# A change to a kernel

A Trainium2 kernel in raw Bass. Each change is traced through the code before it is run; then its result is given, and at the end why.

## The kernel

This version passes the check below. Parts that the changes do not touch are left out, as marked.

~~~python
from contextlib import ExitStack
import concourse.bass as bass
from concourse import mybir
F32 = mybir.dt.float32
F32R = mybir.dt.float32r
I32 = mybir.dt.int32
ACT = mybir.ActivationFunctionType
ALU = mybir.AluOpType
AX = mybir.AxisListType
P = 128
EPS = 1e-5
GATE_FLOOR = 0.25
def adaln_block(nc, x, w1, w2t, b2, mask, u1, v1, u2, v2, b1_main, b1_tail, b2f, ct, wmod, out):
    NB, TOK, D = x.shape
    FB = D // P
    TT = TOK // P
    R = u1.shape[1]
    RB = R // P
    INTER = u2.shape[0]
    IB = -(-INTER // P)
    HALF = 512
    NH = D // HALF
    width = [min(P, INTER - P * i) for i in range(IB)]
    assert width[-1] == P // 2 and TOK == HALF and IB % 2 == 0 and NB % 2 == 0 and RB == 2
    def band_cols(s):
        return max(0, P * (s - 1)), min(D, P * (s + 2))
    off_band = []
    for s in range(FB):
        lo_c, hi_c = band_cols(s)
        for a, e in ((0, lo_c), (hi_c, D)):
            while a < e:
                off_band.append((s, a, min(a + HALF, e)))
                a = min(a + HALF, e)
    SCALE1, BETA1, GA, SCALE2, BETA2 = 0, FB, 2 * FB, 3 * FB, 4 * FB
    NCOL = 4 * FB + RB
    x_tiles = x.rearrange("b (n p) d -> b p n d", p=P)
    out_tiles = out.rearrange("b (n p) d -> b n p d", p=P)
    x2_dram = nc.dram_tensor("x2_dram", [NB, TOK, D], F32, kind="Internal").ap()
    x2_store = x2_dram.rearrange("b (n p) d -> b p n d", p=P)
# ... lines 40 to 45 stand in the diff
        def buf(scope, name, shape, dt=F32):
            return scope.enter_context(nc.sbuf_tensor(name, shape, dt))
        bank = ctx.enter_context(nc.psum_tensor("bank", [P, 8, HALF], F32))
        b1_sb = buf(ctx, "b1_sb", [P, IB, 2])
        p01 = ctx.enter_context(ExitStack())
        attn_hi = buf(p01, "attn_hi", [P, FB, D], F32R)
        with ExitStack() as staging:
            masked = buf(staging, "masked", [P, FB, D])
        off_junk = masked[:, 0, 0:HALF]
        attn_lo = buf(p01, "attn_lo", [P, FB, D], F32R)
# ... lines 56 to 58 left out
        with ExitStack() as p0:
            w1_sb = buf(p0, "w1_sb", [P, FB, D])
            w2t_sb = buf(p0, "w2t_sb", [P, FB, D])
            mask_sb = buf(p0, "mask_sb", [P, FB, D])
            wm_sb = buf(p0, "wm_sb", [P, 2, FB, HALF])
            x0 = buf(p0, "x0", [P, TT, D])
        with ExitStack() as p1:
            xs = buf(p1, "xs", [P, TT, D])
            h1_hi = buf(p1, "h1_hi", [P, FB, TOK], F32R)
            h1_lo = buf(p1, "h1_lo", [P, FB, TOK], F32R)
            xr = buf(p1, "xr", [P, TT, D])
            nrm = buf(p1, "nrm", [P, TT, D])
# ... lines 71 to 75 left out
            pt_st = buf(p1, "pt_st", [P, 2, RB, TOK], F32R)
            beta_rows = pt_st[0:NB, 1].bitcast(F32)
            mod_rows = pt_st[:, 0].bitcast(F32)
            ident = buf(p1, "ident", [P, P])
            table = buf(p1, "table", [P, NB, NCOL])
            b2_sb = buf(p1, "b2_sb", [P, FB])
            minus_half = buf(p1, "minus_half", [P, TT])
            tick = buf(p1, "tick", [P, 1])
            off_any = buf(p1, "off_any", [P, len(off_band)])
            off_max = buf(p1, "off_max", [P, 1])
# ... lines 86 to 91 stand in the diff
            gate_big = buf(p1, "gate_big", [P, 4, NB])
            gb_feat = buf(p1, "gb_feat", [P, FB, NB])
            gb_rows = buf(p1, "gb_rows", [FB * NB, P])
            bn1 = buf(p1, "bn1", [P, TT, 2, 6])
            bn2 = buf(p1, "bn2", [P, TT, 2, 6])
            mv1 = buf(p1, "mv1", [P, TT, 2])
            mv2 = buf(p1, "mv2", [P, TT, 2])
            ve1 = buf(p1, "ve1", [P, TT])
            ve2 = buf(p1, "ve2", [P, TT])
            rstd1 = buf(p1, "rstd1", [P, TT])
            rstd2 = buf(p1, "rstd2", [P, TT])
# ... lines 103 to 105 left out
            now2 = buf(p1, "now2", [P, FB + RB])
            eps = buf(p1, "eps", [P, TT])
        p01.close()
        p2 = ctx
        v1_hi = buf(p2, "v1_hi", [P, RB, 2 * INTER], F32R)
        v1_lo = buf(p2, "v1_lo", [P, RB, 2 * INTER], F32R)
        with ExitStack() as p2a:
            raw = buf(p2a, "raw", [P, 3, RB * HALF])
        x2t = buf(p2, "x2t", [P, TT, D])
        pt = buf(p2, "pt", [P, 2, 2, RB, TOK], F32R)
        u2_hi = buf(p2, "u2_hi", [P, IB, R], F32R)
        u2_lo = buf(p2, "u2_lo", [P, IB, R], F32R)
        v2_hi = buf(p2, "v2_hi", [P, RB, D], F32R)
        v2_lo = buf(p2, "v2_lo", [P, RB, D], F32R)
        act = buf(p2, "act", [P, 2, TOK])
        act_hi = buf(p2, "act_hi", [P, 4, TOK], F32R)
# ... lines 122 to 130 stand in the diff
        wm_in = [sem(f"wm_in{i}") for i in range(3)]
        consts_made = sem("consts_made")
        zero_made = sem("zero_made")
        c_ready = sem("c_ready")
        dve_step = sem("dve_step")
        off_known = sem("off_known")
        flag_known = sem("flag_known")
        attn_mm = sem("attn_mm")
        masked_ready = sem("masked_ready")
# ... lines 140 to 145 left out
        mod_mm = sem("mod_mm")
# ... lines 147 to 153 left out
        gb_ready = sem("gb_ready")
        gb_out = sem("gb_out")
# ... lines 156 to 190 left out
        pt_out = sem("pt_out")
        raw_in = [sem(f"raw_in{i}") for i in range(3)]
        w_hi_ready = sem("w_hi_ready")
        w_ready = sem("w_ready")
        pt_in = [sem("pt_in0"), sem("pt_in1")]
        gate_done = sem("gate_done")
        up_done = sem("up_done")
        silu_done = sem("silu_done")
        act_done = sem("act_done")
        act_hi_ready = sem("act_hi_ready")
        act_lo_ready = sem("act_lo_ready")
        z_step = sem("z_step")
# ... lines 203 to 212 stand in the diff
        NCHUNK = wmod.shape[1] // HALF
        wm_view = wmod.rearrange("(k p) n -> p k n", p=P)
        SA, CA, GA_KIND, SB, CB, GB_KIND = range(6)
        KINDS = [CA, SA, GA_KIND, CB, SB, GB_KIND]
        WM_PLACE = [0, 1] * (NCHUNK // 2 - 1) + [2, 2]
        def chunk_cols(q):
            return slice(KINDS[q // 2] * D + q % 2 * HALF, KINDS[q // 2] * D + (q % 2 + 1) * HALF)
        late_chunk = xs[:].rearrange("p n d -> p (n d)").rearrange("p (k c) -> p k c", k=FB)
        def wm_chunk(q):
# ... lines 222 to 225 left out
        def at_start(b, early=True):
            return isinstance(b, int) and b == 0 and early
        def turn1(b):
            return 0 if isinstance(b, int) and b == 0 else b * 16 - 8
        def turn2(b):
            return b * 16 + (8 if isinstance(b, int) and b == NB - 1 else 16)
        UP = INTER + width[-1]
        GROUPS = [(a, min(a + HALF, INTER)) for a in range(0, INTER, HALF)]
        v1_view = v1.rearrange("(k p) f -> p k f", p=P)
        v2_view = v2.rearrange("(k p) f -> p k f", p=P)
        pieces = []
        piece_of = {}
        for q, (a, e) in enumerate(GROUPS):
            for name, base, at in (("gate", 0, 0), ("up", INTER, UP)):
# ... lines 240 to 242 left out
                pieces.append([(v1_view[:, :, base + f:base + l], P, RB, l - f, RB * (f - a),
                                v1_hi[:, :, at + to:at + to + l - f], v1_lo[:, :, at + to:at + to + l - f])
                               for f, l, to in spans])
                piece_of[name, q] = len(pieces)
            full, rest = (e - a) // P, (e - a) % P
            i0 = a // P
            parts = [(u2[a:a + full * P, :].rearrange("(i p) r -> p i r", p=P), P, full, R, 0,
                      u2_hi[:, i0:i0 + full, :], u2_lo[:, i0:i0 + full, :])]
            if rest:
                parts.append((u2[a + full * P:e, :].rearrange("(i p) r -> p i r", i=1), rest, 1, R, full * R,
                              u2_hi[0:rest, i0 + full:i0 + full + 1, :],
# ... lines 254 to 262 stand in the diff
            return raw[0:rows, slot, off:off + blocks * n].rearrange("p (k n) -> p k n", k=blocks)
        raw_count = []
        seen = [0, 0, 0]
        for m, parts in enumerate(pieces):
# ... lines 267 to 272 stand in the diff
            sp.dma_start(c_sb[:], ct.rearrange("(k p) b -> p k b", p=P)).then_inc(const_in, 16)
            sp.dma_start(b2_sb[:], b2[:, :]).then_inc(const_in, 16)
            sp.dma_start(b1_sb[:, 0:IB - 1, :], b1_main[:, :, :]).then_inc(const_in, 16)
            sp.dma_start(b1_sb[0:width[-1], IB - 1:IB, :], b1_tail[:, :, :]).then_inc(const_in, 16)
            for k in range(FB):
                rows = slice(k * P, (k + 1) * P)
                sp.dma_start(w1_sb[:, k, :], w1[rows, :]).then_inc(w_in[k], 16)
                sp.dma_start(w2t_sb[:, k, :], w2t[rows, :]).then_inc(w_in[k], 16)
            sp.dma_start(x0[:], x_tiles[0]).then_inc(x0_in, 16)
            for half in range(2):
                k = slice(half * FB // 2, (half + 1) * FB // 2)
                sp.dma_start(mask_sb[:, k, :], mask.rearrange("(k p) t -> p k t", p=P)[:, k, :])\
                    .then_inc(mask_in[half], 16)
            def wm_load(q):
                if before(q):
                    sp.wait_ge(mod_mm, before(q)[-1] + 1)
# ... lines 289 to 298 left out
            def raw_load(m):
                if m >= 3:
                    sp.wait_ge(w_ready, m - 2)
                for part in pieces[m]:
                    sp.dma_start(raw_part(m % 3, part), part[0]).then_inc(raw_in[m % 3], 16)
            def iteration(b, has_y, has_prev, has_load, chunks=(), weights=False):
                if weights:
                    wm_load(NCHUNK - 1)
                if has_y:
# ... lines 308 to 311 left out
                    for half in range(2):
                        n = slice(half * TT // 2, (half + 1) * TT // 2)
                        sp.dma_start(xr[:, n, :], x_tiles[b, :, n, :]).then_inc(xr_in[half], 16)
                for q in chunks:
                    if q == NCHUNK - 2:
# ... lines 317 to 326 left out
                if has_y:
                    sp.wait_ge(x2_ready, b * 8 + 4)
                    sp.dma_start(x2_store[b, :, 0:TT // 2, :], xr[:, 0:TT // 2, :]).then_inc(x2_out, 16)
                if has_prev:
                    sp.wait_ge(pt_lo_ready, b * 2)
                    sp.dma_start(pt_dram[b - 1], pt_st[:].bitcast(F32)).then_inc(pt_out, 16)
                if has_y:
                    sp.wait_ge(n2_ready, b * 4 + 4)
                    sp.dma_start(x2_store[b, :, TT // 2:TT, :], xr[:, TT // 2:TT, :]).then_inc(x2_out, 16)
            iteration(0, True, False, True, (6, 7, 8, 9))
            with sp.Fori(1, NB - 2) as b:
# ... lines 338 to 343 stand in the diff
                    sp.wait_ge(x2_out, 32 * NB)
                    sp.dma_start(pt[:, 1].bitcast(F32), pt_dram[1]).then_inc(pt_in[1], 16)
            sp.wait_ge(pt_lo_ready, 2 * NB)
            sp.dma_start(pt_dram[NB - 1], pt_st[:].bitcast(F32)).then_inc(pt_out, 16)
# ... lines 348 to 358 stand in the diff
            def batch(b, q, last):
# ... lines 360 to 368 stand in the diff
                    if not last:
                        sp.wait_ge(out_stored, b * 64 + 16 * n + 16)
                        tile_in(b + 1, n)
            for n in range(TT):
                tile_in(0, n)
            batch(0, 0, False)
            with sp.Fori(1, NB // 2) as i:
                batch(i * 2 - 1, 1, False)
                batch(i * 2, 0, False)
# ... lines 378 to 380 left out
        def _(pe):
# ... lines 382 to 390 left out
            for k in range(FB):
                pe.wait_ge(w_in[k], 32)
                for s in BAND_ORDER:
                    a, e = band_cols(s)
                    last = nc.tensor.matmul(bank[:, s, 0:e - a], w1_sb[:, k, s * P:(s + 1) * P], w2t_sb[:, k, a:e],
# ... lines 396 to 400 left out
            with nc.tensor.If(dense != 0):
                pe.wait_ge(masked_ready, FB)
                for n, (s, a, e) in enumerate(off_band):
                    if n >= 2:
                        pe.wait_ge(dn_masked, n - 1)
                    attn_product(bank[:, n % 2, 0:e - a], s, a, e).then_inc(dn_mm, 1)
            def mod_product(q, rows_bank):
# ... lines 408 to 410 left out
                for k in range(FB):
                    j = k % 4
                    last = nc.tensor.matmul(bank[32 * j:32 * j + 32, rows_bank, :], c_pad[:, k, :],
                                            wm_chunk(q)[:, k, :], start=(k < 4), stop=(k >= 4),
                                            skip_group_check=True)
                last.then_inc(mod_mm, 1)
            def mod_turn(q, turn_bank):
# ... lines 418 to 420 left out
                for j in range(4):
                    cols = slice(j * P, (j + 1) * P)
                    last = nc.tensor.transpose(bank[:, turn_bank, cols], mod_rows[:, q % 2, cols], ident[:])
# ... lines 424 to 437 left out
            def turn(number, k, src=nrm):
                if not (isinstance(number, int) and number < 2):
                    pe.wait_ge(lo_ready, number - 1)
                for n in range(TT):
                    last = nc.tensor.transpose(bank[:, 2 + k % 2, n * P:(n + 1) * P],
# ... lines 443 to 457 left out
            def attn_shift(s, a, e, start, stop):
                h = a // HALF
                return shift_product(0, bank[0:NB, 4 + h, a - h * HALF:e - h * HALF], attn_hi[:, s, a:e],
                                     attn_lo[:, s, a:e], s, start, stop)
            def by_bank(parts):
                return [(s, max(a, h * HALF), min(e, (h + 1) * HALF)) for h in range(NH) for s, a, e in parts
                        if max(a, h * HALF) < min(e, (h + 1) * HALF)]
# ... lines 465 to 467 left out
            for h in range(NH):
                of_bank = [part for part in near if part[1] // HALF == h]
                for part in of_bank[:-1]:
                    attn_shift(*part, part == of_bank[0], False)
            with nc.tensor.If(dense != 0):
                pe.wait_ge(dn_lo, len(off_band))
                for part in by_bank(off_band):
                    attn_shift(*part, False, False)
            for h in range(NH):
                part = [part for part in near if part[1] // HALF == h][-1]
                last = attn_shift(*part, False, True)
            last.then_inc(beta_mm, 1)
            def beta2_product():
                pe.wait_ge(sh_lo_ready, 2)
                pe.wait_ge(u1_ready, 1)
                for k in range(FB):
                    last = shift_product(1, bank[0:NB, 6, 0:R], u1_hi[:, k, :], u1_lo[:, k, :], k,
                                         k == 0, k == FB - 1)
                last.then_inc(beta_mm, 1)
            def beta_turn(v, turn_bank, blocks):
                pe.wait_ge(beta_rows_ready, v + 1)
                for t in range(blocks):
                    last = nc.tensor.transpose(bank[:, turn_bank, t * NB:(t + 1) * NB],
                                               beta_rows[:, t // 4, t % 4 * P:(t % 4 + 1) * P], ident[0:NB, 0:NB])
                last.then_inc(beta_turned, 1)
            def y(b, t):
# ... lines 494 to 499 left out
                acc = bank[:, t % 2, :]
                cols = slice(t * P, (t + 1) * P)
                for s in near[:-1]:
                    three(acc, attn_hi[:, s, cols], attn_lo[:, s, cols], h1_hi[:, s, :], h1_lo[:, s, :],
                          s == near[0], False)
                with nc.tensor.If(dense != 0):
                    pe.wait_ge(lo_ready, first + FB)
                    for s in far:
                        three(acc, attn_hi[:, s, cols], attn_lo[:, s, cols], h1_hi[:, s, :], h1_lo[:, s, :],
                              False, False)
                s = near[-1]
                three(acc, attn_hi[:, s, cols], attn_lo[:, s, cols], h1_hi[:, s, :], h1_lo[:, s, :],
                      False, True).then_inc(y_done, 1)
            def turn_back(b, k):
# ... lines 514 to 520 left out
                for j in range(4):
                    last = nc.tensor.transpose(bank[:, 4 + k % 2, j * P:(j + 1) * P],
                                               g[:, 4 * (k % 2) + j, n * P:(n + 1) * P], ident[:])
                last.then_inc(back_done, 1)
            def p_product(b, k):
# ... lines 526 to 528 left out
                for r in range(RB):
                    cols = slice(r * P, (r + 1) * P)
                    last = three(bank[:, 6 + r, :], u1_hi[:, k, cols], u1_lo[:, k, cols],
# ... lines 532 to 534 left out
            def iteration(b, has_y, has_prev, has_next):
                for t in range(FB):
# ... lines 537 to 562 left out
                    elif at_start(b - 1, t == 6):
                        beta_turn(1, 7, RB)
                    if has_y and not has_next:
                        if t == FB - 2:
                            mod_product(11, 4)
                        elif t == FB - 1:
                            mod_turn(11, 5)
                            pe.wait_ge(mod_read, NCHUNK)
# ... lines 571 to 607 left out
            def h_part(q, i, acc, name, v_hi, v_lo):
                if i % 4 == 0 or i == IB - 1:
                    pe.wait_ge(w_ready, piece_of[name, i // 4])
                for r in range(RB):
                    last = three(acc, v_hi[:, r], v_lo[:, r], pt[:, q, 0, r, :], pt[:, q, 1, r, :],
                                 r == 0, r == RB - 1)
                return last
            def gate_product(b, q, i):
                cols = slice(i * P, i * P + P)
                h_waits(b, q, i)
                h_part(q, i, bank[:, i % 2, :], "gate", v1_hi[:, :, cols], v1_lo[:, :, cols]).then_inc(gate_done, 1)
            def up_product(b, q, i):
                cols = slice(UP + i * P, UP + i * P + P)
                h_part(q, i, bank[:, 2 + i % 2, :], "up", v1_hi[:, :, cols], v1_lo[:, :, cols]).then_inc(up_done, 1)
            def h_product(b, q, i):
# ... lines 623 to 625 left out
                else:
                    h_waits(b, q, i)
                    cols = slice(i * P, i * P + P)
                    h_part(q, i, bank[:, i % 2, :], "up", v1_hi[:, :, cols], v1_lo[:, :, cols]).then_inc(gate_done, 1)
            def z_product(b, q, i):
                pe.wait_ge(act_lo_ready, b * IB + i + 1)
                if i % 4 == 0:
                    pe.wait_ge(w_ready, piece_of["u2", i // 4])
                if at_start(b, i == 0):
                    pe.wait_ge(gb_ready, 1)
                elif i == 0:
                    pe.wait_ge(z_lo_ready, b * 2)
                w = width[i]
                slot = (q * IB + i) % 4
                for r in range(RB):
                    cols = slice(r * P, (r + 1) * P)
                    last = three(bank[:, 4 + r, :], u2_hi[0:w, i, cols], u2_lo[0:w, i, cols],
                                 act_hi[0:w, slot, :], act_lo[0:w, slot, :], i == 0, i == IB - 1)
# ... lines 644 to 656 stand in the diff
                                     v2_hi[:, r, cols], v2_lo[:, r, cols], r == 0, r == RB - 1)
                    last.then_inc(o_mm, 1)
            def batch(b, q, last):
                for i in range(2, IB):
                    h_product(b, q, i)
                    z_product(b, q, i - 2)
                if not last:
                    gate_product(b + 1, 1 - q, 0)
                z_product(b, q, IB - 2)
# ... lines 666 to 671 left out
            pe.wait_ge(mod_placed, NCHUNK)
            nc.tensor.transpose(bank[0:FB * NB, 4, 0:P], gb_feat[:].rearrange("p k b -> p (k b)"),
# ... lines 674 to 692 left out
        def _(ae):
            ae.wait_ge(const_in, 64)
            ae.wait_ge(zero_made, 1)
            nc.scalar.activation(c_pad[:, :, 0:NB], c_sb[:], ACT.Silu).then_inc(c_ready, 1)
            for n, s in enumerate(BAND_ORDER):
                a, e = band_cols(s)
                ae.wait_ge(masked_ready, n + 1)
                nc.scalar.activation(attn_hi[:, s, a:e], masked[:, s, a:e],
                                     ACT.Copy).then_inc(attn_hi_ready, 1)
            ae.wait_ge(flag_known, 1)
            dense = nc.scalar.value_load(dense_flag[0:1, 0:1].bitcast(I32))
            with nc.scalar.If(dense != 0):
                for n, (s, a, e) in enumerate(off_band):
                    ae.wait_ge(dn_masked, n + 1)
                    nc.scalar.activation(attn_hi[:, s, a:e], masked[:, s, a:e],
                                         ACT.Copy).then_inc(dn_hi, 1)
            def shift_hi(v):
                ae.wait_ge(mod_placed, (4, 10)[v])
                nc.scalar.activation(sh_hi[:, v], sh[:, v], ACT.Copy).then_inc(sh_hi_ready, 1)
            def hi(number, k, h_hi, scale):
                ae.wait_ge(turned, number + k + 1)
                nc.scalar.activation(h_hi[:, k, :], bank[:, 2 + k % 2, :], ACT.Copy,
                                     scale=scale[:, k:k + 1]).then_inc(hi_ready, 1)
            def gelu(b, t):
                ae.wait_ge(y_done, b * 8 + t + 1)
                nc.scalar.activation(g[:, t, :], bank[:, t % 2, :], ACT.Gelu,
                                     bias=now_beta[:, t:t + 1]).then_inc(gelu_done, 1)
            def load_now1(b):
                if not at_start(b):
                    ae.wait_ge(lo_ready, turn1(b - 1) + FB)
                    ae.wait_ge(y_done, b * 8)
                nc.scalar.activation(now1[:], table[:, b, SCALE1:SCALE1 + FB], ACT.Copy).then_inc(now1_ready, 1)
                ae.wait_ge(now1_ready, b + 1)
            def iteration(b, has_y, has_prev, has_next):
                def load_ga():
                    nc.scalar.activation(now_ga[:], table[:, b, GA:GA + FB], ACT.Copy).then_inc(now_ga_ready, 1)
                if has_y:
                    if not has_prev:
                        ae.wait_ge(table_ready, 1)
                    else:
                        ae.wait_ge(back_done, b * 8)
                    nc.scalar.activation(now_beta[:], table[:, b, BETA1:BETA1 + FB],
                                         ACT.Copy).then_inc(now_beta_ready, 1)
                    if has_prev:
                        load_ga()
                    ae.wait_ge(now_beta_ready, b + 1)
                for t in range(FB):
                    if has_y:
                        gelu(b, t)
                    if has_y and not has_prev and t == 3:
                        ae.wait_ge(mod_placed, 6)
                        load_ga()
                    if has_prev and 3 <= t <= 6:
                        if t == 3:
                            ae.wait_ge(mod_placed, 8)
                            if not at_start(b - 1):
                                ae.wait_ge(pt_lo_ready, b * 2 - 2)
                            cols = FB if at_start(b - 1) else FB + RB
                            nc.scalar.activation(now2[:, 0:cols], table[:, b - 1, SCALE2:SCALE2 + cols],
                                                 ACT.Copy).then_inc(now2_ready, 1)
                            ae.wait_ge(now2_ready, b)
# ... lines 754 to 765 left out
                for step in range(FB + T1_LAG):
                    if has_next and step >= T1_LAG:
                        hi(turn1(b + 1), step - T1_LAG, h1_hi, now1)
                    if has_prev and step == FB:
                        ae.wait_ge(p_done, b)
                        if at_start(b - 1):
                            ae.wait_ge(table_ready, 2)
                            nc.scalar.activation(now2[:, FB:FB + RB], table[:, 0, BETA2:BETA2 + RB],
                                                 ACT.Copy).then_inc(now_beta2_ready, 1)
                            ae.wait_ge(now_beta2_ready, 1)
                        else:
                            ae.wait_ge(pt_out, b * 16 - 16)
                        for r in range(RB):
                            nc.scalar.activation(pt_st[:, 0, r, :], bank[:, 6 + r, :], ACT.Identity,
                                                 bias=now2[:, FB + r:FB + r + 1]).then_inc(pt_hi_ready, 1)
            def weight_hi(m):
                if m == 0:
                    ae.wait_ge(y_done, FB * NB)
                    ae.wait_ge(mod_mm, NCHUNK)
                if m == piece_of["u2", 0] - 1:
                    ae.wait_ge(x2_out, 32 * NB)
                    ae.wait_ge(turned, 2 * FB * NB)
# ... lines 788 to 795 stand in the diff
            EARLY = (2, 5)
            ae.wait_ge(mod_placed, 2)
            load_now1(0)
            for k in range(FB):
                hi(0, k, h1_hi, now1)
            shift_hi(0)
            iteration(0, True, False, True)
            iteration(1, True, True, True)
            with ae.Fori(2, NB - 1) as b:
# ... lines 805 to 807 left out
            def silu(b, q, i):
                w = width[i]
                ae.wait_ge(gate_done, b * IB + i + 1)
                if not at_start(b, i < 2):
                    ae.wait_ge(act_lo_ready, b * IB + i - 1)
                nc.scalar.activation(act[0:w, i % 2, :], bank[0:w, i % 2, :], ACT.Silu,
                                     bias=b1_sb[0:w, i, 0:1]).then_inc(silu_done, 1)
            def act_hi_part(b, q, i):
                w = width[i]
                slot = (q * IB + i) % 4
                ae.wait_ge(act_done, b * IB + i + 1)
# ... lines 819 to 828 stand in the diff
                if not last:
                    silu(b + 1, 1 - q, 0)
                ae.wait_ge(z_step, b * IB + IB)
                if not at_start(b):
                    ae.wait_ge(o_mm, b * 8)
                for r in range(RB):
                    nc.scalar.activation(z_hi[:, r, :], bank[:, 4 + r, :], ACT.Copy).then_inc(z_hi_ready, 1)
            silu(0, 0, 0)
            batch(0, 0, False)
            with ae.Fori(1, NB // 2) as i:
# ... lines 839 to 842 left out
        def _(dve):
# ... lines 844 to 848 left out
            def stats1(b, halves):
                for m in halves:
# ... lines 851 to 855 left out
                    n, h = m // NH, m % NH
                    nc.vector.bn_stats(bn1[:, n, h, :], src[:, n, h * HALF:(h + 1) * HALF]).then_inc(bn_done, 1)
# ... lines 858 to 862 left out
            def normalise(src, mv, rstd, ready, dst=nrm):
                for n in range(TT):
                    nc.vector.tensor_scalar(dst[:, n, :], src[:, n, :], mv[:, n, 0:1], rstd[:, n:n + 1],
                                            ALU.subtract, ALU.mult).then_inc(ready, 1)
            stats1(0, range(TT * NH))
            for n in range(TT):
# ... lines 869 to 871 left out
            for n, (s, a, e) in enumerate(off_band):
# ... lines 873 to 876 left out
            def mask_product(src_bank, s, a, e, ready):
                nc.vector.tensor_tensor(masked[:, s, a:e], bank[:, src_bank, 0:e - a], mask_sb[:, s, a:e],
                                        ALU.mult).then_inc(ready, 1)
            def attn_rest(s, a, e, ready):
                nc.vector.tensor_tensor(attn_lo[:, s, a:e], masked[:, s, a:e], attn_hi[:, s, a:e],
                                        ALU.subtract).then_inc(ready, 1)
            for n, s in enumerate(BAND_ORDER):
                dve.wait_ge(attn_mm, n + 1)
                mask_product(s, s, *band_cols(s), masked_ready)
            for n, s in enumerate(BAND_ORDER):
# ... lines 887 to 890 left out
            with nc.vector.If(dense != 0):
                dve.wait_ge(attn_lo_ready, FB)
                for n, (s, a, e) in enumerate(off_band):
# ... lines 894 to 897 left out
            def clamp_gate(dst):
                v = mod_sum[:]
                nc.vector.tensor_scalar(gate_sign[:], v, 0.0, 2.0, ALU.is_ge, ALU.mult)
                link(nc.vector.scalar_tensor_tensor(gate_size[:], v, -1.0, v, ALU.mult, ALU.max))
                link(nc.vector.tensor_scalar(gate_big[:], gate_size[:], GATE_FLOOR, None, ALU.max))
                return nc.vector.scalar_tensor_tensor(dst, gate_sign[:], -1.0, gate_big[:], ALU.add, ALU.mult)
            def mod_copy(q, rows_bank):
                dve.wait_ge(mod_mm, q + 1)
                if q >= 2:
                    dve.wait_ge(mod_turned, q - 1)
                nc.vector.tensor_copy(mod_rows[:, q % 2, :], bank[:, rows_bank, :]).then_inc(mod_rows_ready, 1)
            def mod_place(q, turn_bank):
                kind, j0 = KINDS[q // 2], q % 2 * 4
# ... lines 911 to 913 left out
                parts = bank[:, turn_bank, :].rearrange("p (k j c) -> p k c j", k=4, j=4)[:, :, 0:NB, :]
                nc.vector.tensor_reduce(mod_sum[:], parts, AX.X, ALU.add).then_inc(mod_read, 1)
                dve.wait_ge(mod_read, q + 1)
                if kind in (SA, SB):
                    last = nc.vector.tensor_copy(sh[:, kind // 3, j0:j0 + 4, :], mod_sum[:])
                elif kind in (CA, CB):
                    base = {CA: SCALE1, CB: SCALE2}[kind] + j0
                    last = nc.vector.tensor_scalar(table[:, :, base:base + 4].rearrange("p b j -> p j b"), mod_sum[:],
                                                   1.0, None, ALU.add)
                elif kind == GA_KIND:
# ... lines 924 to 932 left out
            def shift_lo(v):
                dve.wait_ge(sh_hi_ready, v + 1)
                nc.vector.tensor_tensor(sh_lo[:, v], sh[:, v], sh_hi[:, v], ALU.subtract).then_inc(sh_lo_ready, 1)
            def beta2_rows():
                dve.wait_ge(beta_mm, 2)
                nc.vector.tensor_copy(beta_rows[:, 0, 0:R], bank[0:NB, 6, 0:R]).then_inc(beta_rows_ready, 1)
            def beta2_place():
                dve.wait_ge(beta_turned, 2)
                nc.vector.tensor_copy(table[:, :, BETA2:BETA2 + RB].rearrange("p b r -> p r b"),
                                      bank[:, 7, 0:RB * NB].rearrange("p (r b) -> p r b", r=RB))\
                    .then_inc(table_ready, 1)
            mod_pair(0)
            def lo(number, k, h_hi, h_lo, scale):
                dve.wait_ge(hi_ready, number + k + 1)
                nc.vector.scalar_tensor_tensor(h_lo[:, k, :], bank[:, 2 + k % 2, :], scale[:, k:k + 1],
                                               h_hi[:, k, :], ALU.mult, ALU.subtract).then_inc(lo_ready, 1)
            def iteration(b, has_y, has_prev, has_next):
                if at_start(b):
                    mod_pair(4)
                if has_prev:
                    dve.wait_ge(rstd2_ready, b)
                    dve.wait_ge(turned, turn2(NB - 1) if isinstance(b, int) and b == NB else turn1(b) + FB)
                    normalise(xr, mv2, rstd2, n2_ready)
                if has_y and not has_next:
                    dve.wait_ge(pt_out, b * 16 - 16)
# ... lines 958 to 962 left out
                for part, halves in enumerate(((0, 1, 2), (3, 4), (5, 6), (7,), ())):
                    if has_y and not has_next and part == 4:
# ... lines 965 to 968 left out
                    if has_next and part == 3:
                        for n in range(TT):
                            aggregate(bn1, mv1, n, b * 16 + 16 if n == 0 else None, mv1_ready)
                    if has_prev and part < 4:
                        for k in (2 * part, 2 * part + 1):
                            lo(turn2(b - 1), k, h2_hi, h2_lo, now2)
                    if at_start(b - 1, part == 0):
                        mod_place(8, 4)
                        mod_place(9, 5)
                    elif at_start(b - 1, part == 1):
                        shift_lo(1)
                    elif at_start(b - 1, part == 2):
                        beta2_rows()
                    elif at_start(b - 1, part == 3):
# ... lines 983 to 987 left out
                for step in range(FB + T1_LAG):
                    k = step - BACK_LAG
                    if has_y and 0 <= k < FB:
                        n, h = k // NH, k % NH
# ... lines 992 to 994 left out
                        half = xr[:, n, h * HALF:(h + 1) * HALF]
                        nc.vector.tensor_tensor(half, bank[:, 4 + h, :], half, ALU.add).then_inc(x2_ready, 1)
                    if has_next and step >= T1_LAG:
                        lo(turn1(b + 1), step - T1_LAG, h1_hi, h1_lo, now1)
                    if has_y and 0 <= k < FB:
                        dve.wait_ge(x2_ready, b * 8 + k + 1)
                        nc.vector.bn_stats(bn2[:, n, h, :], half).then_inc(bn_done, 1)
# ... lines 1002 to 1004 left out
                    if has_prev and step == FB:
                        for r in range(RB):
                            dve.wait_ge(pt_hi_ready, b * 2 - 1 + r)
                            nc.vector.scalar_tensor_tensor(pt_st[:, 1, r, :], bank[:, 6 + r, :],
                                                           now2[:, FB + r:FB + r + 1], pt_st[:, 0, r, :],
                                                           ALU.add, ALU.subtract).then_inc(pt_lo_ready, 1)
# ... lines 1011 to 1027 left out
            nc.vector.tensor_copy(beta_rows, bank[0:NB, 4:4 + NH, :]).then_inc(beta_rows_ready, 1)
            dve.wait_ge(beta_turned, 1)
            nc.vector.tensor_tensor(table[:, :, BETA1:BETA1 + FB].rearrange("p b t -> p t b"),
                                    bank[:, 2, 0:FB * NB].rearrange("p (t b) -> p t b", t=FB),
                                    b2_sb[:].unsqueeze(2).to_broadcast([P, FB, NB]), ALU.add).then_inc(table_ready, 1)
            iteration(0, True, False, True)
            iteration(1, True, True, True)
            with dve.Fori(2, NB - 1) as b:
                iteration(b, True, True, True)
            iteration(NB - 1, True, True, False)
# ... lines 1038 to 1043 stand in the diff
                    up = bank[0:w, 2 + i % 2, :]
                    dve.wait_ge(up_done, b * (IB - 1) + i + 1)
                else:
                    up = bank[P - w:P, i % 2, :]
                    dve.wait_ge(gate_done, b * IB + i + 1)
                dve.wait_ge(silu_done, b * IB + i + 1)
                nc.vector.scalar_tensor_tensor(act[0:w, i % 2, :], up, b1_sb[0:w, i, 1:2],
                                               act[0:w, i % 2, :], ALU.add, ALU.mult).then_inc(act_done, 1)
            def act_lo_part(b, q, i):
                w = width[i]
                slot = (q * IB + i) % 4
                dve.wait_ge(act_hi_ready, b * IB + i + 1)
                nc.vector.tensor_tensor(act_lo[0:w, slot, :], act[0:w, i % 2, :], act_hi[0:w, slot, :],
                                        ALU.subtract).then_inc(act_lo_ready, 1)
            def batch(b, q, last):
                for i in range(2, IB):
                    multiply(b, q, i)
                    act_lo_part(b, q, i - 1)
                act_lo_part(b, q, IB - 1)
                for r in range(RB):
                    dve.wait_ge(z_hi_ready, b * 2 + r + 1)
                    nc.vector.tensor_tensor(z_lo[:, r, :], bank[:, 4 + r, :], z_hi[:, r, :],
# ... lines 1066 to 1088 stand in the diff
                        act_lo_part(b + 1, 1 - q, 0)
            multiply(0, 0, 0)
            multiply(0, 0, 1)
            act_lo_part(0, 0, 0)
            batch(0, 0, False)
            with dve.Fori(1, NB // 2) as i:
                batch(i * 2 - 1, 1, False)
                batch(i * 2, 0, False)
            batch(NB - 1, 1, True)
        @block.gpsimd
        def _(pool):
            nc.gpsimd.memset(c_pad[:], 0.0).then_inc(zero_made, 1)
# ... lines 1101 to 1106 left out
            def rstd(mv, ve, dst, mv_ready, count, ve_count, ready):
                pool.wait_ge(mv_ready, count)
                nc.gpsimd.tensor_tensor(ve[:], mv[:, :, 1], eps[:], ALU.add).then_inc(ve_ready, 1)
                pool.wait_ge(ve_ready, ve_count)
                nc.gpsimd.tensor_tensor(dst[:], ve[:], minus_half[:], ALU.pow).then_inc(ready, 1)
            def gate(b, t):
# ... lines 1113 to 1115 left out
                nc.gpsimd.tensor_tensor(g[:, t, :], g[:, t, :], now_ga[:, t:t + 1].to_broadcast([P, TOK]),
                                        ALU.mult).then_inc(g_ready, 1)
# ... lines 1118 to 1127 left out
            nc.gpsimd.tensor_tensor(u1_lo[:], u1_raw, u1_hi[:], ALU.subtract).then_inc(u1_ready, 1)
            def weight_lo(m):
                for n, part in enumerate(pieces[m]):
                    pool.wait_ge(w_hi_ready, sum(len(p) for p in pieces[:m]) + n + 1)
                    last = nc.gpsimd.tensor_tensor(part[6], raw_part(m % 3, part), part[5], ALU.subtract)
                last.then_inc(w_ready, 1)
# ... lines 1134 to 1138 left out
                    rstd(mv1, ve1, rstd1, mv1_ready, b * 4 + 8, b * 2 + 2, rstd1_ready)
                for t in range(before, FB):
                    gate(b, t)
                if not has_next:
                    weight_lo(0)
                rstd(mv2, ve2, rstd2, mv2_ready, b * 4 + 4, b * 2 + 3 if has_next else b * 2 + 2, rstd2_ready)
            iteration(0, True)
            with pool.Fori(1, NB - 1) as b:
                iteration(b, True)
# ... lines 1148 to 1163 stand in the diff
    import concourse.bacc as bacc
    from concourse.bass_utils import run_bass_kernel_spmd as run
    def get(name):
        return np.asarray(inputs["L0_" + name])
    b1 = get("ffn_b1").reshape(2, -1)
    inter = b1.shape[1]
    whole = inter // P * P
    assert whole < inter
    laid = {
# ... lines 1173 to 1183 left out
        "b2f": get("ffn_b2").reshape(1, -1),
# ... lines 1185 to 1189 left out
    for name in _NAMES:
        a = np.ascontiguousarray(laid[name])
        arrays[f"in_{name}"] = a
        args.append(nc.dram_tensor(f"in_{name}", a.shape, mybir.dt.from_np(a.dtype), kind="ExternalInput").ap())
    out = nc.dram_tensor("out", laid["x"].shape, F32, kind="ExternalOutput").ap()
# ... lines 1195 to 1197 left out
~~~

## The check

Each version is built for the chip and then run in the instruction-level simulator with its race detector on. The run must end, and the outputs must be finite and agree with the reference within bounds. A version can fail by a data race, a semaphore race, a deadlock, NaN or inf, wrong values, a read of memory that it has not written, or a refusal by the build. The simulator fills memory that was never written with NaN and refuses most reads of bytes that still belong to an earlier tile.

## Change 1, to the kernel above

~~~diff
--- before.py
+++ after.py
@@ -40,6 +40,7 @@
     x2_tiles = x2_dram.rearrange("b (n p) d -> b n p d", p=P)
     pt_dram = nc.dram_tensor("pt_dram", [NB, P, 2, RB, TOK], F32, kind="Internal").ap()
     gb_dram = nc.dram_tensor("gb_dram", [NB, 1, D], F32, kind="Internal").ap()
+    gbb2_dram = nc.dram_tensor("gbb2_dram", [NB, 1, D], F32, kind="Internal").ap()
     with ExitStack() as ctx:
         def sem(name):
             return ctx.enter_context(nc.semaphore(name))
@@ -86,6 +87,8 @@
             dense_flag = buf(p1, "dense_flag", [P, 1])
             c_sb = buf(p1, "c_sb", [P, FB, NB])
             c_pad = buf(p1, "c_pad", [P, FB, 32])
+            b2f_rows = c_pad[0:FB * NB].rearrange("p k c -> p (k c)")[:, 0:P]
+            gbb2_rows = b2f_rows
             mod_sum = buf(p1, "mod_sum", [P, 4, NB])
             gate_sign = buf(p1, "gate_sign", [P, 4, NB])
             gate_size = buf(p1, "gate_size", [P, 4, NB])
@@ -122,9 +125,9 @@
         act_lo = buf(p2, "act_lo", [P, 4, TOK], F32R)
         z_hi = buf(p2, "z_hi", [P, RB, TOK], F32R)
         z_lo = buf(p2, "z_lo", [P, RB, TOK], F32R)
-        ffn = buf(p2, "ffn", [P, 3, HALF])
+        v2g = buf(p2, "v2g", [P, RB, D])
         gb_bc = buf(p2, "gb_bc", [P, D])
-        b2f_bc = buf(p2, "b2f_bc", [P, D])
+        gbb2_bc = buf(p2, "gbb2_bc", [P, D])
         const_in = sem("const_in")
         w_in = [sem(f"w_in{k}") for k in range(FB)]
         mask_in = [sem("mask_in0"), sem("mask_in1")]
@@ -203,10 +206,15 @@
         z_hi_ready = sem("z_hi_ready")
         z_lo_ready = sem("z_lo_ready")
         o_mm = sem("o_mm")
-        ffn_sum = sem("ffn_sum")
-        ffn_ready = sem("ffn_ready")
+        v2_in = sem("v2_in")
+        v2_gated = sem("v2_gated")
+        v2_hi_ready = sem("v2_hi_ready")
+        v2_lo_ready = sem("v2_lo_ready")
+        x2_biased = sem("x2_biased")
         out_ready = sem("out_ready")
         b2f_in = sem("b2f_in")
+        gbb2_ready = sem("gbb2_ready")
+        gbb2_in = sem("gbb2_in")
         gb_in = sem("gb_in")
         x2t_in = [sem(f"x2t_in{n}") for n in range(TT)]
         out_stored = sem("out_stored")
@@ -254,9 +262,6 @@
                               u2_lo[0:rest, i0 + full:i0 + full + 1, :]))
             pieces.append(parts)
             piece_of["u2", q] = len(pieces)
-        for h in range(NH):
-            pieces.append([(v2_view[:, :, h * HALF:(h + 1) * HALF], P, RB, HALF, 0,
-                            v2_hi[:, :, h * HALF:(h + 1) * HALF], v2_lo[:, :, h * HALF:(h + 1) * HALF])])
         PIECES = len(pieces)
         def raw_part(slot, part):
             _, rows, blocks, n, off, _, _ = part
@@ -267,6 +272,8 @@
             seen[m % 3] += 16 * len(parts)
             raw_count.append(seen[m % 3])
         BAND_ORDER = [6, 7] + list(range(6))
+        V2_PARTS = [(r, slice(h * HALF, (h + 1) * HALF)) for r in range(RB) for h in range(NH)]
+        V2_FROM = 16
         block = ctx.enter_context(nc.Block())
         @block.sync
         def _(sp):
@@ -338,6 +345,10 @@
                 iteration(b, True, True, True)
             iteration(NB - 2, True, True, False, (10,))
             iteration(NB - 1, True, True, False, (), True)
+            sp.wait_ge(mod_mm, NCHUNK)
+            for k in range(FB):
+                sp.dma_start(b2f_rows[k * NB:(k + 1) * NB, :],
+                             b2f[:, k * P:(k + 1) * P].broadcast_to([NB, P])).then_inc(b2f_in, 16)
             for m in range(3, 7):
                 raw_load(m)
                 if m == 4:
@@ -348,11 +359,23 @@
             sp.wait_ge(gb_ready, 1)
             for k in range(FB):
                 sp.dma_start(gb_dram[:, 0, k * P:(k + 1) * P], gb_rows[k * NB:(k + 1) * NB, :]).then_inc(gb_out, 16)
+            sp.wait_ge(gbb2_ready, 1)
+            for k in range(FB):
+                sp.dma_start(gbb2_dram[:, 0, k * P:(k + 1) * P],
+                             gbb2_rows[k * NB:(k + 1) * NB, :]).then_inc(gb_out, 16)
             for m in range(7, PIECES):
                 raw_load(m)
             sp.wait_ge(pt_out, 16 * NB)
-            sp.wait_ge(gb_out, 16 * FB)
-            sp.dma_start(b2f_bc[:], b2f[:, :].broadcast_to([P, D])).then_inc(b2f_in, 16)
+            sp.wait_ge(gb_out, 2 * 16 * FB)
+            def gates_in(b):
+                if not at_start(b):
+                    sp.wait_ge(v2_lo_ready, b * 4)
+                sp.dma_start(v2g[:], v2_view).then_inc(v2_in, 16)
+                sp.dma_start(gb_bc[:], gb_dram[b].broadcast_to([P, D])).then_inc(gb_in, 16)
+                if not at_start(b):
+                    sp.wait_ge(x2_biased, b * 8)
+                sp.dma_start(gbb2_bc[:], gbb2_dram[b].broadcast_to([P, D])).then_inc(gbb2_in, 16)
+            gates_in(0)
             sp.wait_ge(w_ready, PIECES)
             def tile_in(b, n):
                 sp.dma_start(x2t[:, n, :], x2_tiles[b, n]).then_inc(x2t_in[n], 16)
@@ -360,9 +383,8 @@
                 if not last and not at_start(b):
                     sp.wait_ge(gate_done, b * IB)
                     sp.dma_start(pt[:, 1 - q].bitcast(F32), pt_dram[b + 1]).then_inc(pt_in[1 - q], 16)
-                if not at_start(b):
-                    sp.wait_ge(ffn_ready, b * 8)
-                sp.dma_start(gb_bc[:], gb_dram[b].broadcast_to([P, D])).then_inc(gb_in, 16)
+                if not last:
+                    gates_in(b + 1)
                 for n in range(TT):
                     sp.wait_ge(out_ready, b * 8 + 2 * n + 2)
                     sp.dma_start(out_tiles[b, n], x2t[:, n, :]).then_inc(out_stored, 16)
@@ -644,13 +666,13 @@
                 last.then_inc(z_step, 1)
             def out_product(b):
                 pe.wait_ge(z_lo_ready, b * 2 + 2)
-                pe.wait_ge(w_ready, PIECES)
+                pe.wait_ge(v2_lo_ready, b * 4 + 4)
                 if at_start(b):
                     pe.wait_ge(pt_lo_ready, 2 * NB)
                 for m in range(TT * NH):
                     n, h = m // NH, m % NH
                     if not at_start(b, m < 2):
-                        pe.wait_ge(ffn_sum, b * 8 + max(m - 1, 0))
+                        pe.wait_ge(out_ready, b * 8 + max(m - 1, 0))
                     toks, cols = slice(n * P, (n + 1) * P), slice(h * HALF, (h + 1) * HALF)
                     for r in range(RB):
                         last = three(bank[:, 6 + m % 2, :], z_hi[:, r, toks], z_lo[:, r, toks],
@@ -788,8 +810,6 @@
                     ae.wait_ge(back_done, FB * NB)
                 if m == piece_of["u2", len(GROUPS) - 1] - 1:
                     ae.wait_ge(p_done, NB)
-                if m == PIECES - NH:
-                    ae.wait_ge(pt_out, 16 * NB)
                 ae.wait_ge(raw_in[m % 3], raw_count[m])
                 for part in pieces[m]:
                     nc.scalar.activation(part[5], raw_part(m % 3, part), ACT.Copy).then_inc(w_hi_ready, 1)
@@ -819,10 +839,18 @@
                 if not at_start(b, i < 4):
                     ae.wait_ge(z_step, b * IB + max(i - 3, 0))
                 nc.scalar.activation(act_hi[0:w, slot, :], act[0:w, i % 2, :], ACT.Copy).then_inc(act_hi_ready, 1)
+            def v2_hi_part(b, part):
+                r, cols = V2_PARTS[part]
+                ae.wait_ge(v2_gated, b * 4 + part + 1)
+                if part == 0 and not at_start(b):
+                    ae.wait_ge(o_mm, b * 8)
+                nc.scalar.activation(v2_hi[:, r, cols], v2g[:, r, cols], ACT.Copy).then_inc(v2_hi_ready, 1)
             def batch(b, q, last):
                 for i in range(1, IB):
                     silu(b, q, i)
                     act_hi_part(b, q, i - 1)
+                    if V2_FROM <= i < V2_FROM + 4:
+                        v2_hi_part(b, i - V2_FROM)
                     if at_start(b, EARLY[1] + i - 1 < PIECES):
                         weight_hi(EARLY[1] + i - 1)
                 act_hi_part(b, q, IB - 1)
@@ -1038,6 +1066,9 @@
             dve.wait_ge(gb_turned, 1)
             nc.vector.tensor_copy(gb_rows[:], bank[0:FB * NB, 4, 0:P]).then_inc(gb_ready, 1)
             iteration(NB, False, True, False)
+            dve.wait_ge(gb_ready, 1)
+            dve.wait_ge(b2f_in, 16 * FB)
+            nc.vector.tensor_tensor(gbb2_rows, gb_rows[:], b2f_rows, ALU.mult).then_inc(gbb2_ready, 1)
             def multiply(b, q, i):
                 w = width[i]
                 if w == P:
@@ -1066,23 +1097,12 @@
                                             ALU.subtract).then_inc(z_lo_ready, 1)
                 if not last:
                     multiply(b + 1, 1 - q, 0)
-                if isinstance(b, int) and b == 0:
-                    dve.wait_ge(b2f_in, 16)
-                for m in range(TT * NH + 1):
-                    if m < TT * NH:
-                        dve.wait_ge(o_mm, b * 8 + m + 1)
-                        if not at_start(b, m < 3):
-                            dve.wait_ge(out_ready, b * 8 + (m - 2 if m >= 3 else (-1, 0, -2)[m]))
-                        nc.vector.tensor_tensor(ffn[:, m % 3, :], bank[:, 6 + m % 2, :],
-                                                b2f_bc[:, m % NH * HALF:(m % NH + 1) * HALF],
-                                                ALU.add).then_inc(ffn_sum, 1)
-                    if m == 1:
-                        dve.wait_ge(gb_in, b * 16 + 16)
-                    if m >= 1:
-                        dve.wait_ge(ffn_sum, b * 8 + m)
-                        slot, h = (m - 1) % 3, (m - 1) % NH
-                        nc.vector.tensor_tensor(ffn[:, slot, :], ffn[:, slot, :], gb_bc[:, h * HALF:(h + 1) * HALF],
-                                                ALU.mult).then_inc(ffn_ready, 1)
+                for m in range(TT * NH):
+                    n, h = m // NH, m % NH
+                    half = x2t[:, n, h * HALF:(h + 1) * HALF]
+                    dve.wait_ge(o_mm, b * 8 + m + 1)
+                    dve.wait_ge(x2_biased, b * 8 + m + 1)
+                    nc.vector.tensor_tensor(half, bank[:, 6 + m % 2, :], half, ALU.add).then_inc(out_ready, 1)
                     if m == 3 and not last:
                         multiply(b + 1, 1 - q, 1)
                     if m == 5 and not last:
@@ -1148,16 +1168,28 @@
             iteration(NB - 1, False)
             for m in range(1, PIECES):
                 weight_lo(m)
-            def residual(b):
+            def gate_v2(b):
+                pool.wait_ge(v2_in, b * 16 + 16)
+                pool.wait_ge(gb_in, b * 16 + 16)
+                for part, (r, cols) in enumerate(V2_PARTS):
+                    nc.gpsimd.tensor_tensor(v2g[:, r, cols], v2g[:, r, cols], gb_bc[:, cols],
+                                            ALU.mult).then_inc(v2_gated, 1)
+                for part, (r, cols) in enumerate(V2_PARTS):
+                    pool.wait_ge(v2_hi_ready, b * 4 + part + 1)
+                    nc.gpsimd.tensor_tensor(v2_lo[:, r, cols], v2g[:, r, cols], v2_hi[:, r, cols],
+                                            ALU.subtract).then_inc(v2_lo_ready, 1)
+            def bias_x2(b):
+                pool.wait_ge(gbb2_in, b * 16 + 16)
                 for m in range(TT * NH):
                     n, h = m // NH, m % NH
                     half = x2t[:, n, h * HALF:(h + 1) * HALF]
                     if h == 0:
                         pool.wait_ge(x2t_in[n], b * 16 + 16)
-                    pool.wait_ge(ffn_ready, b * 8 + m + 1)
-                    nc.gpsimd.tensor_tensor(half, ffn[:, m % 3, :], half, ALU.add).then_inc(out_ready, 1)
+                    nc.gpsimd.tensor_tensor(half, gbb2_bc[:, h * HALF:(h + 1) * HALF], half,
+                                            ALU.add).then_inc(x2_biased, 1)
             with pool.Fori(0, NB) as b:
-                residual(b)
+                gate_v2(b)
+                bias_x2(b)
 _NAMES = ["x", "w1", "w2t", "b2", "mask", "u1", "v1", "u2", "v2", "b1_main", "b1_tail", "b2f", "ct", "wmod"]
 def kernel(**inputs):
     import numpy as np
~~~

### Trace

1. The diff, in order:
   - Adds DRAM `gbb2_dram`.
   - Aliases `b2f_rows` and `gbb2_rows` onto `c_pad`.
   - Replaces `ffn` by `v2g`, and `b2f_bc` by `gbb2_bc`.
   - Removes two semaphores and adds seven.
   - Drops the two v2 pieces and adds `V2_PARTS` (4 parts) and `V2_FROM = 16`.
   - SP loads b2f rows, stores gbb2 and runs `gates_in`.
   - PE waits on `v2_lo_ready` and `out_ready`.
   - ACT loses a `pt_out` wait and gains `v2_hi_part`.
   - DVE makes `gbb2_rows` and adds banks 6/7 into `x2t`.
   - Pool runs `gate_v2` and `bias_x2`.

2. Algebra. The old result was x2 + g*(z·v2 + b2f). The new one is (x2 + g*b2f) + z·(v2*g). The gate varies along D, v2's column axis, so `gb_bc[:, cols]` scales the right columns. `gb_rows` row k*NB+b holds columns k*P onward. The b2f DMA fills rows k*NB..(k+1)*NB with `b2f[:, k*P:(k+1)*P]`, the same layout. Values agree.

3. Space. INTER is not printed. `BAND_ORDER` gives FB=8, so D=1024. Taking INTER=2752, IB=22, the p2 bytes are:
   - v1 2*44032 = 88064
   - x2t (over raw) 16384, then pt 16384
   - u2 2*22528 = 45056
   - v2 16384, act 4096, act_hi/lo 16384, z 8192
   - v2g 8192, gb_bc 4096, gbb2_bc 4096, b1_sb 176

   That sums to 227504, against 229376 active per partition. Before the change it was 225456, which passed and is already above 208 KiB, so the 16 KiB scratch evidently is not taken in full here. With IB=20 everything is about 12 KiB smaller. It fits by 1872 bytes if all 224 KiB are open, but the exact limit is not shown. Semaphores grow by five. Part of their list is hidden, yet nothing printed approaches the 256 on the core, of which some are reserved.

4. Is `c_pad` free when b2f lands? PE reads it in every `mod_product`; SP first waits `mod_mm` at NCHUNK, raised by the last one. The memset and the Silu write precede through `zero_made` and `c_ready`. The view takes FB*NB partitions, as `gb_rows` does, and 128 of 256 columns. Closed.

5. Do p2 buffers already in use cover `c_pad`? The printed p1 tensors, xs to nrm, start after attn_hi/lo and end past 147456. Lines 71 to 75 are left out, but u1, h2 and g must be held before `pt_st`. That puts `c_pad` very high, over gb_bc/gbb2_bc rather than weights. Those are first written in `gates_in(0)`, after `sp.wait_ge(gb_out, 2 * 16 * FB)`, which covers all 16 stores from both row buffers. DVE's read of `gb_rows` comes before `gbb2_ready`, so it is covered too.

6. `gb_out` is shared by 16 DMAs, but the wait is for the full 256. `b2f_in` gets 8 DMAs and DVE waits 128. DVE also waits `gb_ready` 1 before reading gb_rows. No partial count is met.

7. ACT loses `ae.wait_ge(pt_out, 16 * NB)`. Does v2_hi still follow the old use of its bytes? `v2_hi_part(0, 0)` waits `v2_gated` 1, Pool waited `v2_in` 16, and SP issued that DMA after `pt_out` 16*NB. The same part comes at i=16, before z_hi is written, so z_hi and z_lo keep that order too. act slots are already in use before the removed wait's place. `v2g` itself is behind `pt_out`.

8. Startup cycle? SP issues b2f before `raw_load(3)`. DVE makes gbb2 after `iteration(NB)` and before its first multiply; SP then stores it and loads pieces 7 to 17 (PIECES=18). ACT handles piece m at i=m-4, so 17 at i=13. Pool ends `weight_lo(17)` and enters `gate_v2(0)`. ACT needs `v2_gated` only at i=16, where IB≥20 leaves room. SP's `gates_in(0)` needs `w_ready` only up to 15 through raw_load. No cycle.

9. Steady state, v2g and gb_bc. `gates_in(1)` waits `v2_lo_ready` 4, and at batch b+1 4(b+1). Each v2_lo increment follows `v2_hi_ready`, hence ACT's read and the gated write. The gb_bc reads are finished as well, since ACT waited on `v2_gated`. `v2_in` and `gb_in` rise to 32 only after Pool passed 16. `gbb2_bc` waits `x2_biased` 8(b+1), so `gbb2_in` cannot run ahead either. The call for b=1 is not `at_start`, so its waits exist.

10. v2_hi/v2_lo reuse. Batch b part 0 waits `o_mm` b*8: all eight PE products of b-1 are done. The other parts follow on ACT, and Pool's v2_lo waits `v2_hi_ready`. PE reads after `v2_lo_ready` b*4+4, which implies v2_hi. Values for b=1: 8 and 8.

11. PSUM banks 6/7. PE at m=2 waits `out_ready` b*8+1, so bank 6 has been read; at m=7 it waits b*8+6, so m=5 on bank 7 has been read. For b>0 and m of 0 or 1 it waits b*8, so the previous batch is fully read. At b=0 the `pt_lo_ready` wait stays.

12. x2t. SP load, then `x2t_in[n]`, Pool in-place add, `x2_biased` b*8+m+1, DVE in-place add, `out_ready`, SP store at b*8+2n+2, `out_stored`, next load. Each link is waited. x2t shares raw bytes, behind `w_ready` PIECES.

13. Does SP block itself? In batch b it waits for `v2_lo_ready` 4(b+1) and `x2_biased` 8(b+1) before storing tiles. These need ACT i=16..19 and x2t tiles loaded earlier, not this batch's stores. Pool then waits in `gate_v2(b+1)` for ACT in batch b+1, while all of b's biasing is done. DVE's `multiply` at m=3 and `act_lo_part` at m=5 sit at the same `out_ready` counts as the old `ffn_sum` counts. PE lines 666 to 671 are left out. Nothing printed closes a loop.

14. Operand rules. Pool touches only SBUF. DVE takes one PSUM input and one SBUF input. ACT Copy to F32R and the Pool subtract use the forms of the weight pieces. The gbb2 product starts all operands at partition 0.

15. Weighing: no ordering fault appears. The riskiest access is the reuse of `c_pad`, closed by `sp.wait_ge(mod_mm, NCHUNK)` before it and the full `gb_out` wait after it. The remaining doubt is the 2048 bytes of growth near the limit and the hidden PE lines. The version is expected to pass.

Verdict before the run: it passes the check (chance of passing: 79 in 100).

### Result

The version passed the check. It also gave the right result on a Trainium2 chip.

## Why change 1 passed

A near version deadlocked:

~~~text
DeadlockException: Deadlock detected!
simulate(): machine quiescent with 26 timeline(s) still parked — deadlock:
  core 0 I-182: parked on SemWait { wait: SyncWait { sync_type: semaphore, id: 157, ant_name: Some("n2_ready"), wait_mode: sem_ge_imm, wait_value: Some(32), wait_reg: None }, receive_overhead_ns: 0 }
  core 0 I-2728: parked on SemWait { wait: SyncWait { sync_type: semaphore, id: 157, ant_name: Some("n2_ready"), wait_mode: sem_ge_imm, wait_value: Some(32), wait_reg: None }, receive_overhead_ns: 12 }
[cut]
~~~

From that version to this one:

~~~diff
--- before.py
+++ after.py
@@ -274,5 +274,5 @@
         BAND_ORDER = [6, 7] + list(range(6))
         V2_PARTS = [(r, slice(h * HALF, (h + 1) * HALF)) for r in range(RB) for h in range(NH)]
-        V2_FROM = 12
+        V2_FROM = 16
         block = ctx.enter_context(nc.Block())
         @block.sync
@@ -1066,8 +1066,8 @@
             dve.wait_ge(gb_turned, 1)
             nc.vector.tensor_copy(gb_rows[:], bank[0:FB * NB, 4, 0:P]).then_inc(gb_ready, 1)
+            iteration(NB, False, True, False)
             dve.wait_ge(gb_ready, 1)
             dve.wait_ge(b2f_in, 16 * FB)
             nc.vector.tensor_tensor(gbb2_rows, gb_rows[:], b2f_rows, ALU.mult).then_inc(gbb2_ready, 1)
-            iteration(NB, False, True, False)
             def multiply(b, q, i):
                 w = width[i]
~~~

The easiest place to break is the DVE queue's wait for `b2f_in`. SP issues the b2f loads only after its own `iteration(NB - 1, True, True, False, (), True)`, which contains `sp.wait_ge(n2_ready, b * 4 + 4)`. For b = NB-1 that is 4*NB. The last four increments come from `normalise(xr, mv2, rstd2, n2_ready)` inside DVE's `iteration(NB, False, True, False)`. This version runs that iteration first and only then `dve.wait_ge(b2f_in, 16 * FB)`, so SP can pass.

The near version had the two in the other order: DVE waited for b2f, and SP waited for `n2_ready`. The message's value 32 is 4*NB for NB = 8. I-182 or I-2728 is likely SP's wait; the message names no engine. The rule comes from the code: an in-order queue may not wait for a load that its own later instructions release.

`V2_FROM` guards a second cycle. `v2_hi_part(0, 0)` needs Pool's `gate_v2(0)`, which follows every `weight_lo(m)`. At i = 12, ACT has done pieces only up to 15, since piece `EARLY[1] + i - 1` comes after the v2 part. If PIECES is 18, 12 deadlocks, while 16 leaves all pieces done at i = 13. That edit alone was not run, and INTER is not printed.

The trace in hindsight. The forecast was right. Step 8 decided it: it places gbb2 "after `iteration(NB)` and before its first multiply" and counts the last piece, 17, at i=13. It does not name SP's `n2_ready` wait for 4*NB, the reason that placement matters, so the central risk is closed only in part. Steps 3 and 8 rest on a guessed INTER of 2752; the sum 227504 recounts correctly for it. Step 5's position of `c_pad` rests on left-out lines and a guess, and step 13 leaves PE lines open. The pass settles that the build had room and that the hidden PE lines close no cycle here. It does not confirm the assumed addresses.

To carry over. When a change makes one queue wait for a load, list every wait the issuing queue passes before that load, and check that none needs an increment from later on the waiting queue. Do the same for work moved into a loop that also feeds the producer.
